# A change to a kernel

A Trainium2 kernel in raw Bass. Each change is traced through the code before it is run; then its result is given, and at the end why.

## The inputs

From the reference program:

~~~python
kernel_name = 'mk_macaron_d1_jaxref_r4_9f8d67'
~~~

The reference program's inputs, by name, type and shape:

~~~text
L0_attn_x: float32 [1, 4096, 256]
L0_attn_Wq: float32 [256, 256]
L0_attn_bq: float32 [256]
L0_attn_Wk: float32 [256, 256]
L0_attn_bk: float32 [256]
L0_attn_Wv: float32 [256, 256]
L0_attn_bv: float32 [256]
L0_attn_Wo: float32 [256, 256]
L0_attn_bo: float32 [256]
L0_ffn_router_weight: float32 [256, 8]
L0_ffn_gate_up_proj: float32 [8, 256, 512]
L0_ffn_gate_up_proj_bias: float32 [8, 512]
L0_ffn_down_proj: float32 [8, 256, 256]
L0_ffn_down_proj_bias: float32 [8, 256]
~~~

## The kernel

This version passes the check below. Parts that the changes do not touch are left out, as marked.

~~~python
from contextlib import ExitStack
import concourse.bass as bass
from concourse import mybir
ALU = mybir.AluOpType
ACT = mybir.ActivationFunctionType
AX = mybir.AxisListType
F32 = mybir.dt.float32
F32R = mybir.dt.float32r
BF16 = mybir.dt.bfloat16
I32 = mybir.dt.int32
U32 = mybir.dt.uint32
P = 128
T, H = 4096, 256
NT = T // P
NG = NT // 2
KC = H // P
E, I = 8, 256
# ... lines 18 to 22 left out
NS = T * TOPK // P + E
NP = NS // 2
FULL = T * TOPK // P + E - 1
RING = 4
# ... lines 27 to 32 left out
GLU_LIMIT = 6.9999536
MASKED = -3.0e38
SKIP = 16384.0
WEIGHTS_AT = {2: 0, 5: 1, 8: 2, 11: 3, 14: 4}
LOADS_AT = {5: 2, 8: 3, 11: 4, 14: 5}
C_ID, C_UP, C_BLK = 0, P, 2 * P
C_COS = 3 * P
C_SIN = C_COS + NT
C_P = C_SIN + NT * ROT
C_EPS = C_P + 2
C_E = C_EPS + 1
NCONST = C_E + E
NB = H
Q32, Q64 = 32, 64
# ... lines 47 to 52 stand in the diff
def repeat(eng, count, body):
    body(0)
    with eng.Fori(1, count) as it:
        body(it)
def stages(eng, step):
    for g in range(4):
        step(g, g, 0)
    with eng.Fori(1, NG // 4 - 1) as it:
        for j in range(4):
            step(it * 4 + j, j, it)
    for g in range(NG - 4, NG):
        step(g, g % 4, g // 4)
class Steps:
    def __init__(self, eng, sem, passed):
        self.eng, self.sem, self.passed, self.n, self.done_in_body = eng, sem, passed, 0, 0
    def hold(self):
        self.eng.sem_inc(self.passed, 1)
    def mark(self, ins):
        self.n = self.n + 1
        self.done_in_body += 1
        ins.then_inc(self.sem, 1)
        return self.n
    def need(self, n):
        self.eng.wait_ge(self.sem, n)
    def done(self, ins):
        self.need(self.mark(ins))
# ... lines 79 to 98 left out
def build(nc, x, Wq, bq, Wk, bk, Wv, bv, Wo, bo, Wr, Wup, bup, Wdn, bdn, consts, out):
# ... lines 100 to 102 left out
    def sem(name):
        return ctx.enter_context(nc.semaphore(name))
    def scratch(name, shape, dt=F32):
        return nc.dram_tensor(name, shape, dt).ap()
    with ctx:
# ... lines 108 to 119 left out
        xT = [sb(f"xT_{h}", [P, 2, 2, KC, P], F32R) for h in ("hi", "lo")]
# ... lines 121 to 131 left out
        slot_gate = sb("slot_gate", [P, RING, 2], F32)
# ... lines 133 to 139 left out
        work = sb("work", [P, WORK], F32)
        ps = ctx.enter_context(nc.psum_tensor("ps", [P, 8, 512], F32))
        ident = cst[:, C_ID:C_ID + P]
        def area(at, *shape, dt=F32):
# ... lines 144 to 146 left out
            words = n // 2 if dt is BF16 else n
            assert at + words <= WORK
            v = work[:, at:at + words]
            if dt is not F32:
# ... lines 151 to 166 left out
        xg = area(0, RING, 2, H + 1)
# ... lines 168 to 170 left out
        ysb = area(4616, RING, 2, H)
# ... lines 172 to 189 left out
        pick = area(7104, NT)
        qin = area(3136, 4, 2, H)
        iint = area(6208, 256, dt=I32)
        bstage = area(2304, NB)
        x_loaded = [sem(f"x_loaded{c}") for c in range(4)]
        consts_loaded = sem("consts_loaded")
        router_loaded = sem("router_loaded")
        out_w_loaded = sem("out_w_loaded")
        raw_loaded = [sem(f"raw_loaded{b}") for b in range(2)]
        raw_hi = sem("raw_hi")
        raw_lo = sem("raw_lo")
        folded = sem("folded")
        up_hi = sem("up_hi")
        qk_loaded, qk_folded, qk_hi, qk_lo = sem("qk_loaded"), sem("qk_folded"), sem("qk_hi"), sem("qk_lo")
# ... lines 204 to 210 stand in the diff
        pool_step = sem("pool_step")
        pool_passed = sem("pool_passed")
        dve_passed = sem("dve_passed")
        class Norm:
            def __init__(self, n):
                s = self.s = lambda name: sem(f"{name}{n}")
                self.var, self.sd, self.norm_in, self.xn = s("var"), s("sd"), s("norm_in"), s("xn")
                self.x_T, self.x_hi, self.x_lo = s("x_T"), s("x_hi"), s("x_lo")
        class Layer(Norm):
            def __init__(self, n):
                super().__init__(n)
                s = self.s
                self.xn_stored = [s(f"xn_stored_{j}") for j in range(2 if n else 4)]
                self.xn_T, self.xn_Tsb = s("xn_T"), s("xn_Tsb")
# ... lines 225 to 229 left out
                self.hot_used, self.routed = s("hot_used"), s("routed")
                self.ones_in = s("ones_in")
                self.gathered = [s(f"gathered_{k}") for k in range(RING)]
                self.scattered = [s(f"scattered_{k}") for k in range(RING)]
                self.gu, self.glu, self.act = s("gu"), s("glu"), s("act")
                self.a_T, self.a_hi, self.a_lo = s("a_T"), s("a_hi"), s("a_lo")
                self.y_ps, self.y_sb = s("y_ps"), s("y_sb")
                self.y_loaded = [s(f"y_loaded_{j}") for j in range(4 if n else 2)]
                self.y_used = s("y_used")
        L = [Layer(0), Layer(1)]
        A = Norm(2)
        qk_ps, qk_sb, rot_parts, rot_done = sem("qk_ps"), sem("qk_sb"), sem("rot_parts"), sem("rot_done")
        xn_hi, xn_lo, rot_cos = sem("xn_hi"), sem("xn_lo"), sem("rot_cos")
        k_hi, k_lo, g_used = sem("k_hi"), sem("k_lo"), sem("g_used")
        q_stored = [sem("q_stored_a"), sem("q_stored_b")]
        q_loaded = [sem(f"q_loaded_{j}") for j in range(4)]
        mid_pe, mid_dve, m_hi, m_lo = sem("mid_pe"), sem("mid_dve"), sem("m_hi"), sem("m_lo")
        q_T, q_hi, q_lo, o_ps, x_done = sem("q_T"), sem("q_hi"), sem("q_lo"), sem("o_ps"), sem("x_done")
        out_stored = sem("out_stored")
        block = ctx.enter_context(nc.Block())
        x_v = x.rearrange("b (p i) h -> p (b i) h", p=P)
        out_v = out.rearrange("b (p i) h -> p (b i) h", p=P)
        xn_v = [d.rearrange("(p i) h -> p i h", p=P) for d in xn_dram]
# ... lines 253 to 258 stand in the diff
                    area(w, 2, QK, NS * 2, dt=BF16).rearrange("p v k (j r) -> p v k j r", r=2))
        @block.sync
        def _(sp):
            sp.dma_start(cst[:, :], consts).then_inc(consts_loaded, 16)
            def load_x(c):
                sp.dma_start(xs[:, 8 * c:8 * c + 8, :], x_v[:, 8 * c:8 * c + 8, :]).then_inc(x_loaded[c], 16)
            load_x(0)
            load_x(1)
            def load_raw(e, b):
                sp.dma_start(raw[:, b, 0:KC * F].rearrange("p (c f) -> p c f", c=KC),
                             Wup[bass.ds(e, 1)].rearrange("a (c p) f -> p (a c) f", p=P)).then_inc(raw_loaded[b], 16)
                sp.dma_start(first_row[:, b, :], Wup[bass.ds(e, 1), 0:1, :].rearrange("a r f -> (a r) f").to_broadcast(
                    [P, F])).then_inc(raw_loaded[b], 16)
                sp.dma_start(up_bias[:, b, :], bup[bass.ds(e, 1)]).then_inc(raw_loaded[b], 16)
                sp.dma_start(raw[:, b, KC * F:KC * (F + H)].rearrange("p (c f) -> p c f", c=KC),
                             Wdn[bass.ds(e, 1)].rearrange("a (c p) f -> p (a c) f", p=P)).then_inc(raw_loaded[b], 16)
            load_raw(0, 0)
            load_x(2)
            load_raw(1, 1)
            load_x(3)
            def load_folded(dst, w, w_bias, loaded):
                sp.dma_start(dst[:, 1, :], w[P:2 * P, :]).then_inc(loaded, 16)
                sp.dma_start(dst[1:P, 0, :], w[1:P, :]).then_inc(loaded, 16)
                sp.dma_start(dst[0:1, 0, :], w_bias.rearrange("(a o) -> a o", a=1)).then_inc(loaded, 16)
            for g in range(NG):
                sp.wait_ge(L[0].xn, g + 1)
                sp.dma_start(pair(xn_v[0], g)[:, :, 0:H - 1], xn_f[g % 4][:, :, 1:H]).then_inc(L[0].xn_stored[g % 4], 16)
                if g in LOADS_AT:
                    sp.wait_ge(raw_lo, LOADS_AT[g] - 1)
                    load_raw(LOADS_AT[g], LOADS_AT[g] % 2)
# ... lines 289 to 295 stand in the diff
            sp.dma_start(first_row[:, 1, 0:H], Wv[0:1, :].to_broadcast([P, H])).then_inc(qk_loaded, 16)
            def wait_scattered(n):
                for k in range(RING):
                    sp.wait_ge(L[n].scattered[k], 16 * sum(halves(s) for s in range(k, NP, RING)))
            wait_scattered(0)
            for b in range(2):
                sp.dma_start(ybuf[:, b], pair(y_v[0], b)).then_inc(L[0].y_loaded[b], 16)
            sp.wait_ge(qk_lo, 1)
            load_folded(wv, Wv, bv, out_w_loaded)
            sp.dma_start(wo, Wo.rearrange("(c p) o -> p c o", p=P)).then_inc(out_w_loaded, 16)
            with sp.Fori(0, NG // 2 - 1) as it:
                for b in range(2):
                    g = it * 2 + b
                    sp.wait_ge(L[0].y_used, g + 1)
                    sp.dma_start(ybuf[:, b], pair(y_v[0], g + 2)).then_inc(L[0].y_loaded[b], 16)
            for b in range(2):
                sp.wait_ge(q_stored[b], 16 * (NG // 2))
            sp.wait_ge(g_used, NG)
            for j in range(4):
                sp.dma_start(qin[:, j], pair(q_dram, j)).then_inc(q_loaded[j], 16)
            with sp.Fori(0, NG // 4 - 1) as it:
                for j in range(4):
                    g = it * 4 + j
                    sp.wait_ge(q_T, g + 1)
                    sp.dma_start(qin[:, j], pair(q_dram, g + 4)).then_inc(q_loaded[j], 16)
            wait_scattered(1)
            for j in range(4):
                sp.dma_start(ybuf[:, j], pair(y_v[1], j)).then_inc(L[1].y_loaded[j], 16)
            def finish(g, j, more):
                sp.wait_ge(L[1].y_used, g + 1)
                if more:
                    sp.dma_start(ybuf[:, j], pair(y_v[1], g + 4)).then_inc(L[1].y_loaded[j], 16)
                sp.dma_start(pair(out_v, g), pair(xs, g)).then_inc(out_stored, 16)
            with sp.Fori(0, NG // 4 - 1) as it:
                for j in range(4):
                    finish(it * 4 + j, j, True)
            for j in range(4):
                finish(NG - 4 + j, j, False)
            sp.wait_ge(out_stored, 16 * NG)
        @block.gpsimd
        def _(pool):
            st = Steps(pool, pool_step, pool_passed)
            pool.dma_start(wr[:, :, :], Wr.rearrange("(c p) e -> p c e", p=P)).then_inc(router_loaded, 16)
            numbers_v = numbers[:, :].rearrange("p (n k) -> p n k", k=2)
            def make_iotas():
                for k, (dst, n, pattern, base) in enumerate((
                        (iotaS, P, [[1, P], [0, 2]], 0),
                        (iotaJ, NS, [[1, NS], [0, 2]], 0),
# ... lines 344 to 350 stand in the diff
                for a in range(KC):
                    for f in range(0, dst.shape[-1], H):
                        ins = nc.gpsimd.tensor_tensor(dst[:, a, f:f + H], src[:, a, f:f + H],
                                                      hi[:, a, f:f + H].bitcast(F32), ALU.subtract)
                return ins
            for e in range(E):
                b = e % 2
                pool.wait_ge(up_hi, 2 * e + 2)
                low(up_w[1][:, :, e, :], raw[:, b, 0:KC * F].rearrange("p (c f) -> p c f", c=KC), up_w[0][:, :, e, :])
                pool.wait_ge(raw_hi, e + 1)
                low(dn_w[1][:, :, e, :], raw[:, b, KC * F:KC * (F + H)].rearrange("p (c f) -> p c f", c=KC),
                    dn_w[0][:, :, e, :]).then_inc(raw_lo, 1)
            def experts(n):
                l = L[n]
                for stored in l.xn_stored:
                    pool.wait_ge(stored, 16 * (NG // len(l.xn_stored)))
                pool.wait_ge(l.gates_stored, 16)
                pool.wait_ge(l.hot_used, NQC)
                nc.gpsimd.memset(xg[:, :, :, 0:1], 1.0).then_inc(l.ones_in, 1)
                pool.wait_ge(l.routed, 1)
                def gather(s):
                    k = s % RING
# ... lines 373 to 383 stand in the diff
                                                oob_is_err=False).then_inc(l.scattered[k], 16)
                for s in range(RING):
# ... lines 386 to 392 stand in the diff
                for s in range(NP - 2, NP):
                    scatter(s)
            experts(0)
            pool.wait_ge(qk_hi, 1)
            low(qk_w[1], qk_raw, qk_w[0]).then_inc(qk_lo, 1)
            def first_pass(g, j, it):
                b = j % 2
                last = isinstance(g, int) and g >= NG - 2
                if not last:
                    v = qk[:, b].rearrange("p u (h j c) -> p u h j c", j=HD // 2, c=2)
                    pool.wait_ge(rot_cos, g + 1)
                    pool.wait_ge(rot_parts, g + 1)
                    r, i = v[:, :, :, 0:ROT, 0], v[:, :, :, 0:ROT, 1]
                    nc.gpsimd.tensor_tensor(r, r, rotr, ALU.subtract)
                    nc.gpsimd.tensor_tensor(i, i, roti, ALU.add).then_inc(rot_done, 1)
                pool.wait_ge(xn_hi, g + 1)
                for u in range(2):
                    ins = nc.gpsimd.tensor_tensor(xn1[1][:, b, u, 0:H], xn_a[:, j, u],
                                                  xn1[0][:, b, u, 0:H].bitcast(F32), ALU.subtract)
                ins.then_inc(xn_lo, 1)
                if not last:
                    pool.wait_ge(k_hi, g + 1)
                    for u in range(2):
                        ins = nc.gpsimd.tensor_tensor(aT[1][:, u].rearrange("p c k -> p (c k)"), qk[:, b, u, H:2 * H],
                                                      aT[0][:, u].rearrange("p c k -> p (c k)").bitcast(F32), ALU.subtract)
# ... lines 418 to 426 left out
        def _(act):
            def bias_row(e, b):
# ... lines 429 to 431 left out
                nc.scalar.activation(into[:, :, 0], rows[:, :, 0], ACT.Copy)
                nc.scalar.activation(into[:, :, 1], rows[:, :, 1], ACT.Copy, bias=1.0).then_inc(bias_in, 1)
            def high_up(e, b, c):
                act.wait_ge(bias_in, e + 1)
                nc.scalar.activation(up_w[0][:, c, e, :], raw[:, b, c * F:(c + 1) * F], ACT.Copy).then_inc(up_hi, 1)
            def high_down(e, b):
                nc.scalar.activation(dn_w[0][:, :, e, :], raw[:, b, KC * F:KC * (F + H)].rearrange("p (c f) -> p c f", c=KC),
                                     ACT.Copy).then_inc(raw_hi, 1)
# ... lines 440 to 465 left out
            def xn_out(l, n, g, b):
                act.wait_ge(l.xn_T, g + 1)
                if n == 1:
                    act.dma_start(pair(xn_v[n], g)[:, :, 0:H - 1], xn_r[:, b, :, 1:H]).then_inc(l.xn_stored[b], 16)
                nc.scalar.activation(xTf[:, b], ps[:, b, :].rearrange("p (u c t) -> p u c t", u=2, c=KC),
                                     ACT.Copy).then_inc(l.xn_Tsb, 1)
            def logits_out(l, g, b):
                act.wait_ge(l.logits, g + 1)
                nc.scalar.activation(pair(logit, g), ps[:, 6 + b, 0:2 * E].rearrange("p (u e) -> p u e", u=2),
                                     ACT.Copy).then_inc(l.logit_sb, 1)
            def norm_step(l, n, g, b, first=False):
                if n == 1 and not (isinstance(g, int) and g == NG - 1):
                    sqrt_var(l, 1 - b, g + 1)
                xn_out(l, n, g, b)
                if not first:
# ... lines 481 to 487 stand in the diff
            for g in range(NG):
                if g % 4 == 1 and g + 3 < NG:
                    span_sqrt(g // 4 + 1)
                if g + 1 < NG:
                    k = (g + 1) % 4
                    wait(act, L[0].xn_stored[k], 16 * ((g + 1) // 4))
                    span_normalise(g + 1)
                norm_step(L[0], 0, g, g % 2, first=g == 0)
                if g in WEIGHTS_AT:
                    e = WEIGHTS_AT[g]
                    bias_row(e, e % 2)
                    for c in range(KC):
                        high_up(e, e % 2, c)
                if g - 1 in WEIGHTS_AT:
# ... lines 502 to 510 left out
            def gates(n):
# ... lines 512 to 517 left out
                if n == 0:
                    high_parts(6)
                for ch in range(NQC):
                    act.wait_ge(l.hot_tile, ch + 1)
                    if ch >= 2:
                        act.wait_ge(l.hot_used, ch - 1)
                    _, ht, values = hot(ch % 2)
                    nc.scalar.activation(values[:, 1], ht, ACT.Copy, scale=cst[:, C_P:C_P + 1]).then_inc(l.hot_hi, 1)
                    if ch == 1:
                        act.wait_ge(l.names_T, 1)
                        nc.scalar.activation(expert[:, :], ps[0:1, 5, 0:NS], ACT.Copy).then_inc(l.names, 1)
                    if n == 0 and ch == 2:
                        bias_row(7, 1)
                    if n == 0 and ch in (3, 4):
                        high_up(7, 1, ch - 3)
# ... lines 533 to 540 stand in the diff
                def a_hi(s, b):
                    act.wait_ge(l.a_T, s + 1)
                    wait(act, l.y_ps, s - 1)
                    n = halves(s)
                    nc.scalar.activation(aTb[b][0][:, 0:n],
                                         ps[:, 6, :].rearrange("p (u c t) -> p u c t", u=2, c=KC)[:, 0:n], ACT.Copy).then_inc(l.a_hi, 1)
                def half_glu(s, b, u):
                    if u == 0:
                        wait(act, l.act, s - 1)
                    act.wait_ge(l.gu, s * 2 + u + 1)
                    nc.scalar.activation(glu[:, b, u, :],
                                         ps[:, 2 + 2 * b + u, :].rearrange("p (f c) -> p f c", c=2)[:, :, 0],
                                         ACT.Gelu_apprx_sigmoid).then_inc(l.glu, 1)
# ... lines 554 to 564 stand in the diff
                        x_hi(s + 1, 1 - b)
                    half_glu(s, b, 0)
                    if halves(s) == 2:
                        half_glu(s, b, 1)
# ... lines 569 to 575 stand in the diff
                def body(it):
                    for d in range(RING):
                        step(it * RING + 1 + d, d, it)
                body(0)
# ... lines 580 to 590 stand in the diff
            nc.scalar.activation(qk_w[0][:, :, :], qk_raw, ACT.Copy).then_inc(qk_hi, 1)
            def xT_high(g, b):
                act.wait_ge(A.x_T, g + 1)
                nc.scalar.activation(xT[0][:, b], ps[:, b, :].rearrange("p (u c t) -> p u c t", u=2, c=KC),
                                     ACT.Copy).then_inc(A.x_hi, 1)
            def qk_out(g, b, k):
                wait(act, q_stored[b], 16 * k)
                wait(act, k_lo, g - 1)
                for u in range(2):
                    act.wait_ge(qk_ps, g * 2 + u + 1)
                    ins = nc.scalar.activation(qk[:, b, u, :], ps[:, 2 + 2 * b + u, :], ACT.Copy)
                ins.then_inc(qk_sb, 1)
            def xn_high(g, j):
                wait(act, g_used, g - 1)
                nc.scalar.activation(xn1[0][:, j % 2, :, 0:H], xn_a[:, j], ACT.Copy).then_inc(xn_hi, 1)
            def scale_cos(g, b):
                act.wait_ge(qk_sb, g + 1)
                for u in range(2):
                    w = qk[:, b, u, :].rearrange("p (h j c) -> p h j c", j=HD // 2, c=2)
                    ins = nc.scalar.activation(w[:, :, 0, :], w[:, :, 0, :], ACT.Copy,
# ... lines 611 to 614 left out
            def k_high(g, b):
                act.wait_ge(rot_done, g + 1)
                wait(act, g_used, g)
                nc.scalar.activation(aT[0].rearrange("p u c k -> p u (c k)"), qk[:, b, :, H:2 * H],
                                     ACT.Copy).then_inc(k_hi, 1)
            def first_pass(g, j, it):
                b, static = j % 2, isinstance(g, int)
                if not (static and g >= NG):
                    wait(act, xn_lo, g - 3)
# ... lines 624 to 640 left out
            def q_high(g, b):
                act.wait_ge(q_T, g + 1)
                nc.scalar.activation(xT[0][:, b], ps[:, 2 + b, :].rearrange("p (u c t) -> p u c t", u=2, c=KC),
                                     ACT.Copy).then_inc(q_hi, 1)
# ... lines 645 to 647 left out
            nc.scalar.activation(qk_w[0][:, :, 0:H], ps[:, 4, :].rearrange("p (a o) -> p a o", a=KC),
                                 ACT.Copy).then_inc(m_hi, 1)
            q_high(2, 0)
            sqrt_var(L[1], 0, 0)
            def second_pass(g, j, it):
                b = j % 2
                static = isinstance(g, int)
# ... lines 655 to 662 left out
        def _(pe):
            def transpose4(bank, src, n=2):
                for u in range(n):
                    for c in range(KC):
                        k = (u * KC + c) * P
                        ins = nc.tensor.transpose(ps[:, bank, k:k + P], src[:, u, c * P:(c + 1) * P], ident)
# ... lines 669 to 679 left out
            def xn_transpose(l, g, j):
                pe.wait_ge(l.xn, g + 1)
                transpose4(j % 2, xn_r[:, j % 2] if l is L[1] else xn_f[j]).then_inc(l.xn_T, 1)
# ... lines 683 to 689 left out
            def layer_norm_loop(l):
                xn_transpose(l, 0, 0)
                def step(g, j, it):
                    if not (isinstance(g, int) and g == NG - 1):
# ... lines 694 to 696 left out
            def route(l):
# ... lines 698 to 703 left out
                for c in range(NQC):
# ... lines 705 to 713 left out
                    if c == 0:
                        pe.wait_ge(l.name_col, 1)
                        nc.tensor.matmul(ps[0:1, 5, 0:P], name_col[:, 0:1], ident, start=True,
                                         stop=True).then_inc(l.names_T, 1)
            def keep_running(count):
                for _ in range(count):
                    nc.tensor.transpose(ps[:, 4, 0:P], ident, ident)
            names = [[pe.alloc_register(f"expert_{k}{u}") for u in range(2)] for k in range(RING)]
            def experts(l):
                keep_running(50)
                pe.wait_ge(l.routed, 1)
                pe.wait_ge(raw_lo, E)
                pe.wait_ge(raw_hi, E)
                pe.wait_ge(l.ones_in, 1)
                def load_names(s, k):
                    pe.load(names[k], expert[0:1, bass.ds(s * 2, 2)])
# ... lines 730 to 740 stand in the diff
                                      up_w[1][:, c, bass.ds(e, 1), :], c == KC - 1, start=c == 0)
                    ins.then_inc(l.gu, 1)
                def a_transpose(s, b):
                    pe.wait_ge(l.act, s + 1)
                    wait(pe, l.a_lo, s)
# ... lines 746 to 754 stand in the diff
                                          dn_w[0][:, c, bass.ds(e[u], 1), :], dn_w[1][:, c, bass.ds(e[u], 1), :],
                                          c == KC - 1)
                    ins.then_inc(l.y_ps, 1)
                def step(s, d, it):
                    b, last = (1 + d) % 2, isinstance(s, int) and s + 1 >= NP
                    if not last:
                        x_transpose(s + 1, 1 - b, (d + 2) % RING, it + (d + 2) // RING)
                    e = named((d + 1) % RING)
                    up(s, b, 0, e[0])
                    if not last:
                        load_names(s + 1, (d + 2) % RING)
                    if halves(s) == 2:
                        up(s, b, 1, e[1])
                    a_transpose(s - 1, 1 - b)
                    if not (isinstance(s, int) and s < 2):
# ... lines 770 to 777 stand in the diff
                up(0, 0, 1, e[1])
                pe.wait_ge(bias_split, 1)
                def body(it):
# ... lines 781 to 791 stand in the diff
            def a_in(g, j):
                pe.wait_ge(A.xn, g + 1)
                transpose4(j % 2, xn_a[:, j]).then_inc(A.x_T, 1)
            def project(g, b):
                for u in range(2):
                    o = ps[:, 2 + 2 * b + u, :]
                    if u == 0:
                        pe.wait_ge(A.x_lo, g + 1)
                    for c in range(KC):
                        ins = product(o, xT[0][:, b, u, c, :], xT[1][:, b, u, c, :], qk_w[0][:, c, :], qk_w[1][:, c, :],
                                      c == KC - 1, start=c == 0)
                    ins.then_inc(qk_ps, 1)
            def key_sums(g, b, first=False, last=False):
                pe.wait_ge(xn_lo, g + 1)
# ... lines 806 to 815 left out
            def first_pass(g, j, it):
                static = isinstance(g, int)
# ... lines 818 to 821 left out
                if static and g == 0:
                    keep_running(12)
                if not (static and g < 3):
                    key_sums(g - 3, (j + 1) % 2, first=static and g == 3, last=static and g == NG + 2)
            keep_running(80)
# ... lines 827 to 847 left out
            def attend(g, b):
                for u in range(2):
                    o = ps[:, 4 + b, u * H:(u + 1) * H]
                    if u == 0:
                        wait(pe, x_done, g - 1)
# ... lines 853 to 855 left out
                    for a in range(KC):
                        ins = product(o, xT[0][:, b, u, a, :], xT[1][:, b, u, a, :], qk_w[0][:, a, 0:H],
# ... lines 858 to 864 left out
            def second_pass(g, j, it):
                b, static = j % 2, isinstance(g, int)
# ... lines 867 to 878 left out
        def _(dve):
# ... lines 880 to 886 left out
            def make_select():
                st.done(v.tensor_tensor(rows, ident[:, 0:E + 1], ident[:, Q32:Q32 + E + 1], ALU.add))
                st.done(v.tensor_tensor(rows, rows, ident[:, Q64:Q64 + E + 1], ALU.add))
                st.done(v.tensor_copy(select[:, :, :], rows[:, :, None].to_broadcast([P, E + 1, P])))
                st.done(v.tensor_scalar(not_first, cst[:, C_P:C_P + 1], 1.0, -1.0, ALU.min, ALU.mult))
            def split_biases():
                dve.wait_ge(bias_loaded, 16 * 6)
                st.done(v.tensor_copy(biases[:, :], bstage))
                st.done(v.tensor_tensor(bstage, bstage, biases[:, :], ALU.subtract))
                for q in (Q32, Q64):
                    st.done(v.tensor_copy(biases[q:q + 32, :], bstage[q:q + 32]))
                st.done(v.tensor_tensor(bstage[Q64:Q64 + 32], bstage[Q64:Q64 + 32], biases[Q64:Q64 + 32, :], ALU.subtract))
                v.tensor_copy(biases[Q64:Q64 + 32, :], bstage[Q64:Q64 + 32]).then_inc(bias_split, 1)
            def fold(e, b, k):
                dve.wait_ge(raw_loaded[b], 64 * (k + 1))
                w = raw[:, b, 0:KC * F].rearrange("p (c f) -> p c f", c=KC)
                v.tensor_tensor(w, w, first_row[:, b, None, :].to_broadcast([P, KC, F]), ALU.subtract).then_inc(folded, 1)
            def fold_rows(w, row):
                v.tensor_tensor(w[:, 1, :], w[:, 1, :], row, ALU.subtract)
# ... lines 906 to 919 left out
            def inverse(l, g, b):
                dve.wait_ge(l.sd, g + 1)
                return st.mark(v.reciprocal(small[:, 12 + 2 * b:14 + 2 * b], small[:, 8 + 2 * b:10 + 2 * b]))
            def normalise(l, dst, g, b, inverted):
                st.need(inverted)
                for u in range(2):
                    ins = v.tensor_scalar(dst[:, u, 0:H], xs[:, bass.ds(g * 2 + u, 1), :].rearrange("p a h -> p (a h)"),
                                          mv[b][u][:, 0:1], small[:, 12 + 2 * b + u:13 + 2 * b + u],
                                          ALU.subtract, ALU.mult)
                ins.then_inc(l.xn, 1)
            def scale_and_shift(l, g, b):
                wait(dve, l.xn, g - 1)
# ... lines 932 to 975 left out
            def span_shifts(c):
                dve.wait_ge(L[0].sd, c + 1)
                wait(dve, L[0].xn, 4 * (c - 1))
# ... lines 979 to 998 left out
            def route(n):
# ... lines 1000 to 1013 left out
                v.tensor_tensor(small[:, 16:16 + NT], top[:, 1, :], top[:, 0, :], ALU.subtract).then_inc(l.gap, 1)
# ... lines 1015 to 1056 left out
                st.done(v.tensor_copy(nam[:, 1, :], ps[:, 3, 0:NS]))
                st.done(v.scalar_tensor_tensor(out=nam[:, 1, :], in0=ps[:, 3, NS:2 * NS], scalar=float(NQ // 2),
                                               in1=nam[:, 1, :], op0=ALU.mult, op1=ALU.add))
                st.done(v.tensor_scalar(nam[:, 0, :], nam[:, 1, :], 0.0, SKIP, ALU.is_equal, ALU.mult))
                v.scalar_tensor_tensor(out=sidx[:, :], in0=nam[:, 1, :], scalar=-1.0, in1=nam[:, 0, :],
                                       op0=ALU.add, op1=ALU.add)
                st.done(v.tensor_scalar(gidx[:, :], nam[:, 1, :], -1.0, 0.0, ALU.add, ALU.max))
                st.done(v.tensor_single_scalar(gidx[:, :], gidx[:, :], 1, ALU.logical_shift_right))
                dve.wait_ge(l.names, 1)
                v.engine_nop().then_inc(l.routed, 1)
                st.done(v.tensor_single_scalar(parity[:, :], sidx[:, :], 1, ALU.bitwise_and))
                st.done(v.tensor_copy(second[:, :], parity[:, :]))
                st.done(v.tensor_scalar(sign[:, :], second[:, :], -1.0, 0.5, ALU.mult, ALU.add))
                st.done(v.tensor_scalar(second[:, :], second[:, :], 0.5, None, ALU.mult))
# ... lines 1071 to 1083 stand in the diff
                def a_lo(s, b):
                    dve.wait_ge(l.a_hi, s + 1)
                    n = halves(s)
                    v.tensor_tensor(aTb[b][1][:, 0:n],
                                    ps[:, 6, :].rearrange("p (u c t) -> p u c t", u=2, c=KC)[:, 0:n],
                                    aTb[b][0][:, 0:n].bitcast(F32), ALU.subtract).then_inc(l.a_lo, 1)
                def clip(s, b, u):
                    if u == 0:
                        wait(dve, l.act, s)
                    dve.wait_ge(l.glu, s * 2 + u + 1)
                    return v.tensor_scalar(upv[:, u, :],
                                           ps[:, 2 + 2 * b + u, :].rearrange("p (f c) -> p f c", c=2)[:, :, 1],
                                           1.0 - LIMIT, 1.0 + LIMIT, ALU.max, ALU.min)
                def activate(s, b, between=None):
                    n = halves(s)
                    ins = clip(s, b, 0)
                    if between is not None:
                        between()
                    if n == 2:
                        ins = clip(s, b, 1)
# ... lines 1104 to 1111 stand in the diff
                        x_lo(s + 1, 1 - b, (d + 2) % RING)
                    activate(s, b)
                    a_lo(s - 1, 1 - b)
                def body(it):
                    for d in range(RING):
                        step(it * RING + 1 + d, d)
                st.loop((NP - 1) // RING, RING, body)
# ... lines 1119 to 1126 stand in the diff
                def add(c):
                    return v.tensor_tensor(pair(xs, g), pair(xs, g), ybuf[:, j, :, c, :], ALU.add)
                first = st.mark(add(0))
                if between is not None:
                    between()
                st.need(first)
                add(1).then_inc(l.y_used, 1)
            route(0)
            experts(L[0])
            def xT_low(g, b):
                dve.wait_ge(A.x_hi, g + 1)
                v.tensor_tensor(xT[1][:, b], ps[:, b, :].rearrange("p (u c t) -> p u c t", u=2, c=KC),
                                xT[0][:, b].bitcast(F32), ALU.subtract).then_inc(A.x_lo, 1)
            def rotate(g, b):
                dve.wait_ge(qk_sb, g + 1)
                wait(dve, rot_done, g)
# ... lines 1143 to 1147 left out
            def rotate_whole(g, b):
# ... lines 1149 to 1158 left out
                v.tensor_tensor(r, r, rotr, ALU.subtract)
                v.tensor_tensor(i, i, roti, ALU.add).then_inc(rot_done, 1)
            def key_low(g, b):
                dve.wait_ge(k_hi, g + 1)
                v.tensor_tensor(aT[1].rearrange("p u c k -> p u (c k)"), qk[:, b, :, H:2 * H],
                                aT[0].rearrange("p u c k -> p u (c k)").bitcast(F32), ALU.subtract).then_inc(k_lo, 1)
            def first_pass(g, j, it):
                b, static = j % 2, isinstance(g, int)
# ... lines 1167 to 1188 left out
            def q_low(g, b):
                dve.wait_ge(q_hi, g + 1)
                v.tensor_tensor(xT[1][:, b], ps[:, 2 + b, :].rearrange("p (u c t) -> p u c t", u=2, c=KC),
                                xT[0][:, b].bitcast(F32), ALU.subtract).then_inc(q_lo, 1)
# ... lines 1193 to 1200 left out
            v.tensor_tensor(qk_w[1][:, :, 0:H], ps[:, 4, :].rearrange("p (a o) -> p a o", a=KC),
                            qk_w[0][:, :, 0:H].bitcast(F32), ALU.subtract).then_inc(m_lo, 1)
# ... lines 1203 to 1209 left out
            def second_pass(g, j, it):
                b, static = j % 2, isinstance(g, int)
# ... lines 1212 to 1215 left out
                wait(dve, l1.xn_stored[b], 16 * k)
# ... lines 1217 to 1266 left out
~~~

## The check

Each version is built for the chip and then run in the instruction-level simulator with its race detector on. The run must end, and the outputs must be finite and agree with the reference within bounds. A version can fail by a data race, a semaphore race, a deadlock, NaN or inf, wrong values, a read of memory that it has not written, or a refusal by the build. The simulator fills memory that was never written with NaN and refuses most reads of bytes that still belong to an earlier tile.

## Change 1, to the kernel above

~~~diff
--- before.py
+++ after.py
@@ -47,6 +47,10 @@
 WORK = 8192
 def halves(s):
     return min(2, FULL - 2 * s) if isinstance(s, int) else 2
+def turned(s):
+    return s + 2
+def evicted(s, u):
+    return s + 1 if isinstance(s, int) and s < NP - 3 else NP - 3 + 2 * (s - NP + 3) + u + 1
 def wait(eng, sem, n):
     if not (isinstance(n, int) and n <= 0):
         eng.wait_ge(sem, n)
@@ -204,7 +208,7 @@
         bias_in = sem("bias_in")
         bias_loaded = sem("bias_loaded")
         bias_split = sem("bias_split")
-        bias_zeroed = sem("bias_zeroed")
+        first_tile_in = sem("first_tile_in")
         consts_made = sem("consts_made")
         iotas_made = sem("iotas_made")
         dve_step = sem("dve_step")
@@ -253,6 +257,8 @@
         y_v = [d.rearrange("(p i k) h -> p i k h", p=P, k=TOPK) for d in y_dram]
         def pair(v, g):
             return v[:, bass.ds(g * 2, 2)]
+        def y_bank(s):
+            return {NP - 3: 0, NP - 1: 1}.get(s, 7) if isinstance(s, int) else 7
         def hot(b):
             h, j, w = ((0, 512, 800), (6208, 6720, 1376))[b]
             return (area(h, QK, P, 2, dt=BF16), area(j, QK, NS, 2, dt=BF16),
@@ -289,7 +295,7 @@
             for e in (6, 7):
                 sp.wait_ge(raw_lo, e - 1)
                 load_raw(e, e % 2)
-            sp.wait_ge(L[0].routed, 1)
+            sp.wait_ge(L[0].x_T, turned(RING))
             for w, w_bias, c in ((Wq, bq, 0), (Wk, bk, H)):
                 load_folded(qk_raw[:, :, c:c + H], w, w_bias, qk_loaded)
                 sp.dma_start(first_row[:, 0, c:c + H], w[0:1, :].to_broadcast([P, H])).then_inc(qk_loaded, 16)
@@ -344,7 +350,7 @@
                         (numbers_v, NQ // 2, [[2, NQ // 2], [1, 2]], 1))):
                     st.done(nc.gpsimd.iota(iint[:, 0:n * 2], pattern=pattern, base=base, channel_multiplier=0))
                     st.done(nc.gpsimd.tensor_copy(dst[:, :, :], iint[:, 0:n * 2].rearrange("p (a b) -> p a b", b=2)))
-            nc.gpsimd.memset(bstage, 0.0).then_inc(bias_zeroed, 1)
+            st.mark(nc.gpsimd.memset(bstage, 0.0))
             make_iotas()
             pool.sem_inc(iotas_made, 1)
             def low(dst, src, hi):
@@ -373,11 +379,11 @@
                     for u in range(halves(s)):
                         pool.indirect_dma_start(xg[:, k, u, 1:H + 1], None, xn_dram[n],
                                                 bass.IndirectOffsetOnAxis(ap=gidx[:, 2 * s + u:2 * s + u + 1], axis=0)
-                                                ).then_inc(l.gathered[k], 16)
+                                                ).then_inc(first_tile_in if s == 0 and u == 0 else l.gathered[k], 16)
                 def scatter(s):
                     k = s % RING
-                    pool.wait_ge(l.y_sb, s + 1)
                     for u in range(halves(s)):
+                        pool.wait_ge(l.y_sb, evicted(s, u))
                         pool.indirect_dma_start(y_dram[n],
                                                 bass.IndirectOffsetOnAxis(ap=sidx[:, 2 * s + u:2 * s + u + 1], axis=0),
                                                 ysb[:, k, u, :], None, bounds_check=T * TOPK - 1,
@@ -386,7 +392,7 @@
                     gather(s)
                 for s in range(NP):
                     if s + RING < NP:
-                        pool.wait_ge(l.x_lo, s + 1)
+                        pool.wait_ge(l.x_lo, turned(s))
                         gather(s + RING)
                     if s >= 2:
                         scatter(s - 2)
@@ -481,7 +487,7 @@
                     logits_out(l, g - 1, 1 - b)
             span_sqrt(0)
             span_normalise(0)
-            act.wait_ge(bias_zeroed, 1)
+            act.wait_ge(pool_step, 1)
             for q in (0, Q32, Q64):
                 act.dma_start(bstage[q:q + E, :], bdn).then_inc(bias_loaded, 16)
                 act.dma_start(bstage[q + E:q + E + 1, :], bo.rearrange("(a o) -> a o", a=1)).then_inc(bias_loaded, 16)
@@ -533,8 +539,13 @@
                     if n == 0 and ch == 5:
                         high_down(7, 1)
             def experts(l):
+                def x_hi_tile(b, u):
+                    act.wait_ge(l.x_T, u + 1)
+                    nc.scalar.activation(xT[0][:, b, u],
+                                         ps[:, 5 * u, 0:KC * P].rearrange("p (c t) -> p c t", c=KC),
+                                         ACT.Copy).then_inc(l.x_hi, 1)
                 def x_hi(s, b):
-                    act.wait_ge(l.x_T, s + 1)
+                    act.wait_ge(l.x_T, turned(s))
                     n = halves(s)
                     nc.scalar.activation(xT[0][:, b, 0:n],
                                          ps[:, b, :].rearrange("p (u c t) -> p u c t", u=2, c=KC)[:, 0:n], ACT.Copy).then_inc(l.x_hi, 1)
@@ -554,11 +565,13 @@
                 def y_out(s, k, rounds):
                     act.wait_ge(l.y_ps, s + 1)
                     wait(act, l.scattered[k], 32 * rounds)
-                    act.wait_ge(l.x_lo, s + 1)
+                    act.wait_ge(l.act, s + 1)
+                    late = isinstance(s, int) and s >= NP - 3
                     for u in range(halves(s)):
-                        ins = nc.scalar.activation(ysb[:, k, u, :], ps[:, 7, u * H:(u + 1) * H], ACT.Copy,
+                        ins = nc.scalar.activation(ysb[:, k, u, :], ps[:, y_bank(s), u * H:(u + 1) * H], ACT.Copy,
                                                    scale=slot_gate[:, k, u:u + 1])
-                    ins.then_inc(l.y_sb, 1)
+                        if late or u == 1:
+                            ins.then_inc(l.y_sb, 1)
                 def step(s, d, it):
                     b = (1 + d) % 2
                     if not (isinstance(s, int) and s + 1 >= NP):
@@ -569,7 +582,8 @@
                     a_hi(s - 1, 1 - b)
                     if not (isinstance(s, int) and s < 2):
                         y_out(s - 2, (d + 3) % RING, it - (d == 0))
-                x_hi(0, 0)
+                x_hi_tile(0, 0)
+                x_hi_tile(0, 1)
                 half_glu(0, 0, 0)
                 x_hi(1, 1)
                 half_glu(0, 0, 1)
@@ -580,11 +594,21 @@
                 body(1)
                 with act.Fori(2, (NP - 1) // RING) as it:
                     body(it)
-                for s in range((NP - 1) // RING * RING + 1, NP):
+                for s in range((NP - 1) // RING * RING + 1, NP - 2):
                     step(s, (s - 1) % RING, (s - 1) // RING)
-                y_out(NP - 2, (NP - 2) % RING, (NP - 2) // RING)
+                def y_last(s):
+                    y_out(s, s % RING, s // RING)
+                x_hi(NP - 1, 1)
+                half_glu(NP - 2, 0, 0)
+                a_hi(NP - 3, 1)
+                y_last(NP - 4)
+                half_glu(NP - 2, 0, 1)
+                y_last(NP - 3)
+                a_hi(NP - 2, 0)
+                half_glu(NP - 1, 1, 0)
+                y_last(NP - 2)
                 a_hi(NP - 1, 1)
-                y_out(NP - 1, (NP - 1) % RING, (NP - 1) // RING)
+                y_last(NP - 1)
             gates(0)
             experts(L[0])
             act.wait_ge(qk_folded, 1)
@@ -730,11 +754,21 @@
                 def named(k):
                     return [pe.snap(r, min_val=0, max_val=E - 1) for r in names[k]]
                 def x_transpose(s, b, k, rounds):
-                    pe.wait_ge(l.gathered[k], 32 * rounds + 16 * halves(s))
+                    pe.wait_ge(l.gathered[k], 32 * rounds + 16 * (1 if k == 0 else halves(s)))
                     transpose4(b, xg[:, k], halves(s)).then_inc(l.x_T, 1)
+                def x_transpose_tile(u):
+                    if u == 0:
+                        pe.wait_ge(first_tile_in, 16 * (2 if l is L[1] else 1))
+                    else:
+                        pe.wait_ge(l.gathered[0], 16)
+                    for c in range(KC):
+                        ins = nc.tensor.transpose(ps[:, 5 * u, c * P:(c + 1) * P], xg[:, 0, u, c * P:(c + 1) * P], ident)
+                    ins.then_inc(l.x_T, 1)
                 def up(s, b, u, e):
-                    if u == 0:
-                        pe.wait_ge(l.x_lo, s + 1)
+                    if isinstance(s, int) and s == 0:
+                        pe.wait_ge(l.x_lo, u + 1)
+                    elif u == 0:
+                        pe.wait_ge(l.x_lo, turned(s))
                     o = ps[:, 2 + 2 * b + u, :]
                     for c in range(KC):
                         ins = product(o, xT[0][:, b, u, c, :], xT[1][:, b, u, c, :], up_w[0][:, c, bass.ds(e, 1), :],
@@ -746,9 +780,10 @@
                     transpose4(6, act_v[:, b], halves(s)).then_inc(l.a_T, 1)
                 def down(s, b, e):
                     pe.wait_ge(l.a_lo, s + 1)
-                    wait(pe, l.y_sb, s)
+                    if y_bank(s) == 7:
+                        wait(pe, l.y_sb, min(s, NP - 3) if isinstance(s, int) else s)
                     for u in range(halves(s)):
-                        o = ps[:, 7, u * H:(u + 1) * H]
+                        o = ps[:, y_bank(s), u * H:(u + 1) * H]
                         bias(o, e[u])
                         for c in range(KC):
                             ins = product(o, aTb[b][0][:, u, c, :], aTb[b][1][:, u, c, :],
@@ -770,8 +805,9 @@
                         down(s - 2, b, named((d + 3) % RING))
                 load_names(0, 0)
                 load_names(1, 1)
-                x_transpose(0, 0, 0, 0)
-                keep_running(12)
+                x_transpose_tile(0)
+                keep_running(6)
+                x_transpose_tile(1)
                 e = named(0)
                 up(0, 0, 0, e[0])
                 x_transpose(1, 1, 1, 0)
@@ -781,11 +817,23 @@
                     for d in range(RING):
                         step(it * RING + 1 + d, d, it)
                 repeat(pe, (NP - 1) // RING, body)
-                for s in range((NP - 1) // RING * RING + 1, NP):
+                for s in range((NP - 1) // RING * RING + 1, NP - 2):
                     step(s, (s - 1) % RING, (s - 1) // RING)
-                down(NP - 2, 0, named((NP - 2) % RING))
+                def down_last(s):
+                    down(s, s % 2, named(s % RING))
+                x_transpose(NP - 1, 1, (NP - 1) % RING, (NP - 1) // RING)
+                e = named((NP - 2) % RING)
+                up(NP - 2, 0, 0, e[0])
+                load_names(NP - 1, (NP - 1) % RING)
+                a_transpose(NP - 3, 1)
+                down_last(NP - 4)
+                up(NP - 2, 0, 1, e[1])
+                down_last(NP - 3)
+                a_transpose(NP - 2, 0)
+                up(NP - 1, 1, 0, named((NP - 1) % RING)[0])
+                down_last(NP - 2)
                 a_transpose(NP - 1, 1)
-                down(NP - 1, 1, named((NP - 1) % RING))
+                down_last(NP - 1)
             layer_norm_loop(L[0])
             route(L[0])
             experts(L[0])
@@ -1071,13 +1119,20 @@
                 if n == 0:
                     split_biases()
             def experts(l):
-                def x_lo(s, b, k):
-                    dve.wait_ge(l.x_hi, s + 1)
-                    n = halves(s)
-                    for u in range(n):
+                def gates_in(s, k):
+                    for u in range(halves(s)):
                         v.scalar_tensor_tensor(out=slot_gate[:, k, u:u + 1], in0=xg[:, k, u, H:H + 1],
                                                scalar=sign[:, bass.ds(s * 2 + u, 1)],
                                                in1=second[:, bass.ds(s * 2 + u, 1)], op0=ALU.mult, op1=ALU.add)
+                def x_lo_tile(b, u):
+                    dve.wait_ge(l.x_hi, u + 1)
+                    v.tensor_tensor(xT[1][:, b, u], ps[:, 5 * u, 0:KC * P].rearrange("p (c t) -> p c t", c=KC),
+                                    xT[0][:, b, u].bitcast(F32), ALU.subtract).then_inc(l.x_lo, 1)
+                def x_lo(s, b, k):
+                    dve.wait_ge(l.x_hi, turned(s))
+                    n = halves(s)
+                    if not (isinstance(s, int) and s == 1):
+                        gates_in(s, k)
                     v.tensor_tensor(xT[1][:, b, 0:n],
                                     ps[:, b, :].rearrange("p (u c t) -> p u c t", u=2, c=KC)[:, 0:n],
                                     xT[0][:, b, 0:n].bitcast(F32), ALU.subtract).then_inc(l.x_lo, 1)
@@ -1104,8 +1159,11 @@
                     st.done(ins)
                     v.scalar_tensor_tensor(out=act_v[:, b, 0:n], in0=glu[:, b, 0:n], scalar=GLU_LIMIT,
                                            in1=upv[:, 0:n, :], op0=ALU.min, op1=ALU.mult).then_inc(l.act, 1)
-                x_lo(0, 0, 0)
+                x_lo_tile(0, 0)
+                x_lo_tile(0, 1)
+                gates_in(0, 0)
                 activate(0, 0, lambda: x_lo(1, 1, 1))
+                gates_in(1, 1)
                 def step(s, d):
                     b = (1 + d) % 2
                     if not (isinstance(s, int) and s + 1 >= NP):
@@ -1119,8 +1177,12 @@
                 if l is L[0]:
                     dve.wait_ge(qk_loaded, 16 * 9)
                     fold_rows(qk_raw, first_row[:, 0, :]).then_inc(qk_folded, 1)
-                for s in range((NP - 1) // RING * RING + 1, NP):
+                for s in range((NP - 1) // RING * RING + 1, NP - 2):
                     step(s, (s - 1) % RING)
+                x_lo(NP - 1, 1, (NP - 1) % RING)
+                activate(NP - 2, 0, lambda: a_lo(NP - 3, 1))
+                a_lo(NP - 2, 0)
+                activate(NP - 1, 1)
                 a_lo(NP - 1, 1)
             def combine(l, g, j, k, between=None):
                 dve.wait_ge(l.y_loaded[j], 16 * (k + 1))
~~~

### Trace

1. Hunks in order.
   - `turned(s)` and `evicted(s, u)` are new count helpers.
   - `bias_zeroed` goes and `first_tile_in` comes.
   - `y_bank` maps NP-3 to bank 0, NP-1 to bank 1, all others to bank 7.
   - SP waits `x_T` at `turned(RING)` in place of `routed`.
   - The `bstage` memset is marked on `pool_step`, and ACT waits for 1 there.
   - `gather` sends tile (0,0) to `first_tile_in`; `scatter` waits per half; the refill waits `x_lo` at `turned(s)`.
   - ACT gets `x_hi_tile`, a `y_out` with an `act` wait, and a new tail.
   - PE gets `x_transpose_tile` (banks 0 and 5), new `down` waits and a new tail.
   - DVE splits `gates_in` from `x_lo`, adds `x_lo_tile` and reorders the tail.

2. Constants: the ring code is consistent with TOPK = 2, so NS = 72, NP = 36, FULL = 71. `halves(35)` = 1 and all others are 2. The loops cover s = 1..32; `range(33, 34)` leaves step 33, then 34 and 35 by hand.

3. Do the counts of `x_T`, `x_hi` and `x_lo` fit? Pair 0 makes two increments (1, 2), pair 1 makes 3, pair s makes s + 2, which is `turned(s)`. The tile waits are `u + 1`, and `up(0, ...)` waits `u + 1` too. They agree.

4. Gather counts. `gathered[0]` gets 16 from tile (0,1), then 32 per pair. Pair 4 waits 32 + 16 = 48, exactly the total then; pair 32 waits 256 + 16, also exact. Slot 3 for pair 35 waits 256 + 16 and gets that. `first_tile_in` reaches 16 in layer 0 and 32 in layer 1, matching the wait. Could gather(4) help to meet the wait for 16 on `gathered[0]`? It is issued only after `x_lo` is 2, which follows the transpose that waited, so no.

5. Eviction counts. `y_out` increments once for s up to 32, so 33 in all; pair 33 gives 34 and 35, pair 34 gives 36 and 37, pair 35 gives 38. `evicted(33, 0)` = 33 + 0 + 0 + 1 = 34, `evicted(34, 1)` = 33 + 2 + 2 = 37, `evicted(35, 0)` = 38. All match. `down(34)` waits `min(34, 33)` = 33, which is pair 32 leaving bank 7; pair 33 sits in bank 0, so that suffices.

6. Banks in the tail. `down(33)` writes bank 0 after `a_lo` 34; on DVE `a_lo(33)` follows `x_lo(34)`, the last reader of bank 0, and that in turn followed `x_hi(34)`. `down(35)` writes bank 1 after `a_lo` 36, later than `x_lo(35)`. At the start, tile 1 uses bank 5; the ACT read of names there is ended by `dve.wait_ge(l.names, 1)` before `routed`, for which PE waits. `up(1, 1, 1)` reuses bank 5 after `x_lo` 3. No conflict here.

7. Could the new tail deadlock? PE: transpose 35, up 34 half 0, a_transpose 33, down 32, up 34 half 1, down 33, a_transpose 34, up 35, down 34, a_transpose 35, down 35. ACT reaches `a_hi(33)` after `half_glu(34, 0, 0)`; it needs `a_T` 34 and `y_ps` 32, both earlier on PE. DVE's `a_lo(33)` inside `activate(34)` needs `a_hi` 34, which follows. `half_glu(34, 0, 1)` needs `y_last(32)` first, that is `y_ps` 33, `scattered[0]` 256 and `act` 33; `down(32)` needs `a_lo` 33 from step 33. `y_last(33)` needs `act` 34 from step 33. `a_hi(34)` needs `act` 35 through `a_T`, which needs glu 70, already issued. The chain runs out.

8. `bias_zeroed` to `pool_step`: the memset is the first `mark` printed, so value 1 is its increment; the iota behind it makes 2. Both are on Pool, which the Trainium skill describes as a strict FIFO queue, though it warns that consecutive Pool instructions are no barrier between cores. An instruction completes only when all eight cores are done. A weak point, but the increments come in queue order, so 1 is taken as the memset's.

9. `slot_gate`: who writes it before ACT's `scale=slot_gate[...]`? `gates_in(0, 0)` stands before `activate(0, ...)`, whose increment makes `act` 1, and `y_out(0)` waits `act` 1. `gates_in(1, 1)` stands before `activate(1)`, and `y_out(1)` waits `act` 2. The write side is covered by the new `act` wait.

10. The read side: `gates_in` reads `in0=xg[:, k, u, H:H + 1]`. What keeps the ring refill off these bytes? `gather(s + RING)` writes `xg[:, k, u, 1:H + 1]`, columns 1..256, so column H = 256 is included. Its guard is `pool.wait_ge(l.x_lo, turned(s))`. Before the change, the gate instructions stood in front of the `tensor_tensor` that carried the `x_lo` increment, so that wait covered them.

11. Now for pair 0: DVE issues `x_lo_tile(0, 0)`, `x_lo_tile(0, 1)` (making `x_lo` 2), then `gates_in(0, 0)`. On Pool, s = 0 waits `x_lo` 2 and issues gather(4) into slot 0. `gates_in(0, 0)` comes after the increment that releases the DMA, and it raises no semaphore. Does another line order it? Pool's loop holds only the `x_lo` wait before gather(4); the first scatter comes at s = 2. Nothing orders the DMA write of `xg[:, 0, :, 256]` with the DVE read.

12. Pair 1 is wider: `activate(0, 0, lambda: x_lo(1, 1, 1))` raises `x_lo` to 3 in the middle, then DVE still waits glu 2 for `clip(0, 0, 1)` and runs the product before `gates_in(1, 1)`. Gather(5) into slot 1 is released at 3. During that time PE must finish `up(0, 0, 1)` and ACT a Gelu, so the roughly 2 µs DMA may land first, and the gates would be pair 5's. For s of 2 and more, `gates_in` precedes the increment inside `x_lo`, and the guard holds.

13. Weighing: counts, banks and tail order close. The fault certain on every schedule is the missing order between gather(4)/gather(5) and `gates_in(0, 0)`/`gates_in(1, 1)` on column H of `xg`. Wrong gate values could follow from it, but the race detector would meet the unordered pair first. Forecast: a data race on `xg`.

Verdict before the run: it fails with a data race (chance of passing: 4 in 100).

### Result

The version failed with a data race.

~~~text
RaceCondition: Single-core race (core 0)
WRITE(work) without proper synchronization with prior op READ(work) which is DVE instruction #171, but this WRITE is only synchronized with DVE instructions through #170. The current op is SDMA packets on SWDGE queue 0 (qPoolDynamic) engines 0,1,2,3,4,5,6,7,8,9,10,11,12,13,14,15 (#9 on engine 0).
Prior Instruction I-7760 : DVE TensorScalarPtr out=[dt.float32@slot_gate_set:[[8, 128], [1, 1]]] in=[dt.float32@work_set+256:[[8192, 128], [1, 1]], dt.float32@sign_set:[[72, 128], [1, 1]], dt.float32@second_set:[[72, 128], [1, 1]]] op0=AluOpType.mult reverse0=False op1=AluOpType.add reverse1=False apply_transpose=False is_tensor_scalar_addr=False is_scalar_tensor_tensor=True is_tensor_tensor_scan=False negate_second_output=False 
Current Instruction I-465 :  PL DMACopy out=[dt.float32@work_set+1:[[8192, 128], [1, 256]]] in=[dt.float32@xn_dram0_set:[[256, 4096], [1, 256]], dt.uint32@gidx_set+8:[[72, 128], [1, 1]], R[Pool_last_index_463]] queue=qPoolDynamic mode=Copy oob_is_err=True cce_op=AluOpType.bypass single_packet=False ant_dge_precooked=False  update:S[gathered_00]+=16
~~~

## Trying a fix

Steps 10 to 12 found it. The READ at `work_set+256`, DVE #171, is `gates_in(0, 0)` on column H of slot 0; the WRITE at `work_set+1`, with `gidx_set+8` and `gathered_00`, is `gather(4)`. `x_lo` covers DVE only through #170. A wait on `act` for s below 2 covers both early pairs and leaves their gate instructions where the change put them.

~~~diff
--- before.py
+++ after.py
@@ -394,4 +394,6 @@
                     if s + RING < NP:
                         pool.wait_ge(l.x_lo, turned(s))
+                        if s < 2:
+                            pool.wait_ge(l.act, s + 1)
                         gather(s + RING)
                     if s >= 2:
~~~

`act` 1 comes from a DVE instruction behind `gates_in(0, 0)`, and `act` 2 from one behind `gates_in(1, 1)`, so both refills follow the reads. The kept `x_lo` wait still covers the transposes. No deadlock shows: `activate(0)` and `activate(1)` need pairs 0 to 2, all gathered before the loop. Every `act` increment is on DVE, in order. The remaining risk is a later fault hidden so far, in the new tail or at SP's moved `qk_raw` loads. Chance of passing: 85 in 100.

The patched version passed the check.

The pass confirms that waiting for `act` 1 and 2 orders the first two refills behind their gate reads; the patched version was not run on a chip. It cures the fault and keeps the new places of `gates_in`. It asks for more than the reads need: `gather(4)` no longer overlaps the rest of `activate(0)`, nor `gather(5)` `activate(1)`. The pass does not test the two waits apart.

## Why change 1 failed

A wait protects only the reads made by the instruction whose increment it counts, and the reads ordered before that increment, on the same queue or through other waits, as the transposes on PE are. The rule comes from the code and from the message's own count of DVE instructions. Before the change, the gate reads stood inside `x_lo`, ahead of the incrementing `tensor_tensor`.

On a chip (not run) the gates could come out wrong: without the patch no wait orders the DMA write with the reads.

The trace in hindsight. The forecast was right. Steps 10 and 11 decided it. Step 12's second case, pair 1 against `gather(5)`, is not in the message; the patched version removes it too.

Step 2 inferred TOPK = 2, whose line is left out; the 72-wide `sign_set` rows fit its NS = 72. Step 8 closed on an assumption about Pool increment order; the patched version keeps that wait, so the simulator accepts it, which settles nothing about a chip. The new SP wait on `x_T` was listed in step 1 but never traced; the patched version keeps it.

To carry over. When reads are split away from the instruction whose increment releases a buffer's refill, check that every read of that buffer still precedes an increment for which the refill waits, including a single column read for another purpose and the hand-written first trips.
